# A change to a kernel

A Trainium2 kernel in Tile. Each change is traced through the code before it is run; then its result is given, and at the end why.

## The inputs

The reference program's inputs, by name, type and shape:

~~~text
x: float32 [4, 56, 56, 256]
L0_conv_wq: float32 [256, 256]
L0_conv_bq: float32 [256]
L0_conv_wk: float32 [256, 256]
L0_conv_bk: float32 [256]
L0_conv_wv: float32 [256, 256]
L0_conv_bv: float32 [256]
L0_conv_wo: float32 [256, 256]
L0_conv_bo: float32 [256]
L1_conv_global_feat: float32 [8, 256]
L1_conv_pos: float32 [8, 1024, 3]
L1_conv_W_adj: float32 [256, 256]
L1_conv_W_aff: float32 [256, 256]
L1_conv_b_aff: float32 [256]
L1_conv_ln_gamma: float32 [256]
L1_conv_ln_beta: float32 [256]
L2_conv_w_qkv: float32 [256, 768]
L2_conv_b_qkv: float32 [768]
L2_conv_w_proj: float32 [256, 256]
L2_conv_b_proj: float32 [256]
L2_conv_rpb0: float32 [4, 13, 13]
L2_conv_rpb1: float32 [4, 13, 13]
L3_conv_qkv_weight: float32 [768, 256]
L3_conv_qkv_bias: float32 [768]
L3_conv_proj_weight: float32 [256, 256]
L3_conv_proj_bias: float32 [256]
L3_conv_rel_bias_table: float32 [169, 8]
L3_conv_rel_index: int32 [2401]
~~~

## The kernel

This version passes the check below. Parts that the changes do not touch are left out, as marked.

~~~python
from contextlib import ExitStack
import numpy as np
import concourse.bass as bass
import concourse.tile as tile
from concourse import mybir
from concourse._compat import with_exitstack
from concourse.masks import make_identity
FP = mybir.dt.float32
I32 = mybir.dt.int32
AF = mybir.ActivationFunctionType
ALU = mybir.AluOpType
AX = mybir.AxisListType
PSUM = bass.MemoryType.PSUM
NIMG = 4
S = 56
T = S * S
C = 256
P = 128
CC = C // P
HD = 32
NH = 8
SCALE = HD ** -0.5
NCH = 7
CH = T // NCH
QT = 112
NT = T // QT
PAD = S + 6
KP = 2 * PAD
G2 = S // 2
WN = 49
WC = 8 * WN
# ... lines 32 to 38 left out
TR = 7
NB0 = S // TR
BT = TR * S
COLS = (0, 16, 28, 40, 56)
NTC = 4
# ... lines 44 to 51 left out
def row_runs(k0, nk, n):
    at = 0
    while at < nk:
        r, c = divmod(k0 + at, n)
        rows = (nk - at) // n if c == 0 else 1
        cols = n if c == 0 and rows else min(n - c, nk - at)
        rows = max(rows, 1)
# ... lines 59 to 68 left out
    out, at = {}, 0
# ... lines 70 to 78 left out
    out, at = {}, 0
# ... lines 80 to 85 left out
def _constants():
# ... lines 87 to 99 left out
    for (a, b), (y0, (x0, x1), (r0, nr), (c0, n), nk, second, at) in types.items():
# ... lines 101 to 110 left out
    rows = np.array([[1, 1], [0, 1], [1, 0]], f)
# ... lines 112 to 141 left out
def fused_blocks(ctx: ExitStack, tc: tile.TileContext, d: dict):
# ... lines 143 to 197 left out
    with tc.tile_pool(name="setup", bufs=1) as sp:
# ... lines 199 to 226 left out
        NR = 169
# ... lines 228 to 235 left out
        hot = sp.tile([P, 2, WN, 98], FP, name="hot")
# ... lines 237 to 253 left out
        for ty in range(4):
# ... lines 255 to 291 left out
    def attend(pool, width, head, units, po, sums):
        q, k, mask, v = units
# ... lines 294 to 307 left out
            at = pool.tile([KP, 4 * QT], FP, tag="at", name="at", bufs=3)
# ... lines 309 to 331 left out
    def out_project(w, bias, attn, g):
        for m in range(CC):
            pm = project(w, m * P, lambda h: attn[:, h, :], CH)
            xs = xT[:, m, g * CH:(g + 1) * CH]
# ... lines 336 to 338 left out
    def layer0():
        with tc.tile_pool(name="l0", bufs=1) as big, tc.tile_pool(name="l0w", bufs=2) as pool:
# ... lines 341 to 369 left out
            mask = m0.to_broadcast([QT, 2, 8 * PAD])
# ... lines 371 to 393 left out
    def layer1():
        with tc.tile_pool(name="l1", bufs=1) as big, tc.tile_pool(name="l1w", bufs=2) as pool:
# ... lines 396 to 447 left out
                    at = pool.tile([QT, 4 * QT], FP, tag="at", name="at1", bufs=3)
# ... lines 449 to 482 left out
    def layer2():
        with tc.tile_pool(name="l2", bufs=1) as big, tc.tile_pool(name="l2w", bufs=2) as pool:
# ... lines 485 to 489 left out
            def by_class(dst, src, act, first):
                rows = src.shape[1] // (2 * S)
# ... lines 492 to 537 left out
            for g in range(NCH):
# ... lines 539 to 549 left out
                for i in range(4):
# ... lines 551 to 582 left out
                    for head in range(4, 8, 2):
                        attend(pool, 8 * S, head, (
# ... lines 585 to 587 left out
                            [(u * QT, n, lambda h, slot=slot, n=n: v2[:n, a, b, slot, (h - 4) * HD:(h - 3) * HD])
                             for u, (slot, n) in enumerate(vt2)],
# ... lines 590 to 598 left out
    def layer3(store_rows):
        with tc.tile_pool(name="l3", bufs=1) as big, tc.tile_pool(name="l3w", bufs=2) as pool:
            gst = group_stats(big)
            for wr in range(8):
                rows = [(0, 7, 7 * wr + 3)] if wr < 7 else [(0, 4, S - 4), (4, 3, 0)]
                def pieces(win, h):
                    for i0, n, r0 in rows:
                        img = xT[:, h, r0 * S:(r0 + n) * S].rearrange("p (r c) -> p r c", c=S)
                        yield (win[:, 0:7, i0:i0 + n, :].rearrange("p w i j -> p i w j"),
                               img[:, :, 3:52].rearrange("p r (w j) -> p r w j", j=7))
                        yield win[:, 7, i0:i0 + n, 0:4], img[:, :, 52:56]
                        yield win[:, 7, i0:i0 + n, 4:7], img[:, :, 0:3]
# ... lines 611 to 633 left out
                sums = pool.tile([98, 4, NH], FP, tag="sums", name="sums3")
                ty = 2 * (wr == 7)
                for head in range(0, NH, 2):
# ... lines 637 to 646 left out
                    nc.vector.tensor_tensor(
                        lg[:, :, 0:3, :], sv[:, :, 0:3, :],
                        mk[:, ty].rearrange("p j (o k) -> p j o k", o=1).to_broadcast([98, 2, 3, 98]), ALU.add)
                    nc.vector.tensor_tensor(lg[:, :, 3, :], sv[:, :, 3, :], mk[:, ty + 1], ALU.add)
# ... lines 651 to 660 left out
                        at = pool.tile([98, WC], FP, tag="at", name="at3", bufs=3)
# ... lines 662 to 676 left out
                for _, n, r0 in rows:
                    store_rows(r0, n)
    for b in range(NIMG):
        def store_rows(r0, n):
            nc.sync.dma_start(out=out[b].rearrange("(h p) t -> p h t", p=P)[:, :, r0 * S:(r0 + n) * S],
                              in_=xT[:, :, r0 * S:(r0 + n) * S])
            if b + 1 < NIMG:
                load_rows(b + 1, r0, n)
        layer0()
# ... lines 686 to 689 left out
def direct_blocks(ctx: ExitStack, tc: tile.TileContext, d: dict, watch):
# ... lines 691 to 695 left out
    stream_of = [[d["x"][b] for b in range(NIMG)]]
    stream_of += [[dram.tile([C, T], FP, name=f"x{l}_{b}") for b in range(NIMG)] for l in range(1, 4)]
    stream_of += [[d["out"][b] for b in range(NIMG)]]
# ... lines 699 to 719 left out
        return ps.tile(shape, FP, tag=tag, name="ps_" + tag, bufs=bufs)
# ... lines 721 to 727 left out
    parts_of = [NCH, NB0, NCH, 2 * NSB]
    raw = [[const.tile([P, CC, n, 6], FP, name=f"st{l}_{b}") for b in range(NIMG)] for l, n in enumerate(parts_of)]
    stats, pending = {}, []
    seen_parts = {}
    def add_stats(l, b, i, x):
        if l < 4:
            for h in range(CC):
                nc.vector.bn_stats(out=raw[l][b][:, h, i, :], in_=x[:, h, :])
            seen_parts[l, b] = seen_parts.get((l, b), 0) + 1
# ... lines 737 to 762 left out
    def step_stats():
        if pending:
            pending.pop(0)()
    def known(l, b):
        while (l, b) not in stats:
            pending.pop(0)()
# ... lines 769 to 784 left out
    def value_tiles(v, a, c, n, xn, w, bias, dst):
# ... lines 786 to 788 left out
        mine = sizes[2 * a:2 * a + 2]
        for j, k in enumerate(mine):
# ... lines 791 to 794 left out
        for k in sorted(set(mine)):
            js = [j for j, kj in enumerate(mine) if kj == k]
# ... lines 797 to 808 left out
    def attend_quads(pool, units):
        def logits(w):
# ... lines 811 to 813 left out
            for u, (k, q, *_) in enumerate(w["pieces"]):
# ... lines 815 to 819 left out
            nc.scalar.activation(ev[1], s[1][:nk, :, :nu * nq], AF.Exp, accum_out=w.get("sum"))
            nc.vector.tensor_tensor(ev[0], s[0][:nk, :, :nu * nq], w["mask"].to_broadcast([nk, 2, nu * nq]), ALU.add)
            nc.scalar.activation(ev[0], ev[0], AF.Exp)
            nc.gpsimd.tensor_tensor(ev[1], ev[1], w["emask"].to_broadcast([nk, 2, nu * nq]), ALU.mult)
        def products(w):
            nk, nq = w["nk"], w["nq"]
            for k in range(2):
                for u, (_, _, v, start, stop) in enumerate(w["pieces"]):
# ... lines 828 to 832 left out
        held, done = None, no_step
        for w in units:
            logits(w)
            done()
            w["fill"]()
            if held:
                products(held)
                done = held["done"]
            held = w
        done()
        products(held)
        held["done"]()
    def attend_pairs(pool, units):
        def logits(w):
# ... lines 847 to 850 left out
            for i, (k, q, _) in enumerate(w["quads"]):
# ... lines 852 to 855 left out
            for a in range(2):
# ... lines 857 to 859 left out
                if a == 0:
                    nc.vector.tensor_tensor(parts(ev), parts(sv), w["mask"], ALU.add)
# ... lines 862 to 865 left out
                w["e"].append(e)
# ... lines 867 to 873 left out
        def products(w):
            nk, nq = w["nk"], w["nq"]
            for k in range(2):
                for i, (_, _, v) in enumerate(w["quads"]):
# ... lines 878 to 883 left out
                                start=(u == 0), stop=(u == 1 - k))
        held = None
        for w in units:
            logits(w)
            if held:
                both(held)
            w["fill"]()
            if held:
                products(held)
                held["done"]()
            held = w
# ... lines 895 to 906 stand in the diff
    hr = lambda j: slice(j * HD, (j + 1) * HD)
    def layer0(early, big, pool, brief):
        types, width = tile_types()
        xs, looks = {}, {}
        def load(r, held=xs, tag="x"):
            b, g = divmod(r, NCH)
            held[r] = brief.tile([P, CC, CH], FP, tag=tag, name="x0", bufs=3 if tag == "x" else 4)
            nc.sync.dma_start(out=held[r], in_=tokens_of(0, b, g * CH, CH))
        def first_look(r):
            add_stats(0, *divmod(r, NCH), looks.pop(r))
        q = {(0, i): brief.tile([P, CC, BT], FP, tag="q", name="q0", bufs=6) for i in range(3)}
        for r in (3, 4, 5, 6, 0, 1, 2):
            load(r, *(() if r < 3 else (looks, "xs")))
            if r < 3:
                add_stats(0, 0, r, xs[r])
            else:
                first_look(r)
# ... lines 924 to 934 left out
        vd = [dram.tile([T, C], FP, name=f"vd0_{b}") for b in range(NIMG)]
        xns, attns, ahead = {}, {}, []
        def prepare(r):
            c = r % NCH
            xn = xns[r] = brief.tile([P, CC, CH + P // 2], FP, tag="xn", name="xn0")
            x = xs.pop(r)
            at = left(c, CH)
            for h in range(CC):
                normalise(xn[:, h, at:at + CH], x[:, h, :], known(0, r // NCH), h)
            if at:
                end = left(c - 1, CH) + CH
                nc.scalar.copy(xn[:, :, :at], ahead[0][:, :, end - at:end])
            ahead[:] = [xn]
            if 3 < r + 2 < NIMG * NCH:
                load(r + 2)
        def project_rows(r):
            b, g = divmod(r, NCH)
            xn = xns.pop(r)
            at = left(g, CH)
            v = brief.tile([P, 4, C], FP, tag="v", name="v0", bufs=1)
            def values(a):
                value_tiles(v, a, g, CH, xn, wv, bv0, vd[b])
            def keys(m):
                pm = project(wk, m * P, lambda h: xn[:, h, at:at + CH], CH)
                rows = pm.rearrange("p (r c) -> p r c", c=S)
                for i in range(NTC):
                    c0, n = key_range(*COLS[i:i + 2])
                    dst = (kE if i in (0, NTC - 1) else kI)[:, m, i // 2, 8 * g:8 * (g + 1), :]
                    nc.scalar.activation(dst, rows[:, :, c0:c0 + n], AF.Identity, bias=bk0[:, m:m + 1])
            def queries(m):
                pm = project(wq, m * P, lambda h: xn[:, h, at:at + CH], CH)
                y = 8 * g
                while y < 8 * (g + 1):
                    i, y1 = y // TR, min((y // TR + 1) * TR, 8 * (g + 1))
                    if (b, i) not in q:
                        q[b, i] = brief.tile([P, CC, BT], FP, tag="q", name="q0", bufs=6)
                    nc.scalar.activation(q[b, i][:, m, (y - TR * i) * S:(y1 - TR * i) * S],
# ... lines 972 to 978 stand in the diff
            (r0, _), (x0, x1) = key_range(TR * g, TR * (g + 1)), COLS[t:t + 2]
            _, _, (_, nr), _, nk, second, at = types[ty]
            c0, n = key_range(x0, x1)
            nq = TR * (x1 - x0)
            kk = (kE if t in (0, NTC - 1) else kI)[:, :, t // 2].rearrange("p q r c -> p q (r c)")
            qq = q[b, g].rearrange("p q (r c) -> p q r c", c=S)[:, :, :, x0:x1]
            box = {}
            def gather():
                box["o"] = psum_tile("o", 2)
                box["v"] = pool.tile([P, 2, C], FP, tag="vp", name="vp0", bufs=3)
                src = vd[b][:, :]
                for u, k0 in enumerate((0, second)):
                    for p, y, x, rows, cols in row_runs(k0, nk, n):
                        nc.sync.dma_start(out=box["v"][p:p + rows * cols, u, :], in_=bass.AP(
                            src.tensor, src.offset + ((r0 + y) * S + c0 + x) * C, [[S * C, rows], [C, cols], [1, C]]))
            def finish():
                pv = box["o"][:, :4 * nq].rearrange("p (q k c) -> p q k c", q=CC, c=nq)
                rs = pool.tile([P, CC * QT], FP, tag="rs", name="rs0")[:, :CC * nq]
                rv = rs.rearrange("p (q c) -> p q c", q=CC)
                if ty == (1, 1):
                    nc.vector.reciprocal(rv, pv[:, :, 1, :])
                else:
                    nc.vector.tensor_tensor(
                        rv, pv[:, :, 1, :],
                        outside[:, 3 * ty[0] + ty[1]:3 * ty[0] + ty[1] + 1, :nq].to_broadcast([P, CC, nq]), ALU.add)
                    nc.vector.reciprocal(rv, rv)
                seen_by_row(pool, rs, NTC * r + t)
                nc.vector.tensor_tensor(
                    attns[r].rearrange("p q (r c) -> p q r c", c=S)[:, :, :, x0:x1],
                    pv[:, :, 0, :].rearrange("p q (r c) -> p q r c", c=x1 - x0),
                    rs.rearrange("p (q r c) -> p q r c", q=CC, c=x1 - x0), ALU.mult)
            def quad(hq):
                def keys(j, u):
                    k0 = r0 * n + u * second
                    return kk[hr(j), hq, k0:k0 + nk]
                return (keys, lambda j: qq[hr(j), hq],
                        lambda j, u: box["v"][:nk, u, (4 * hq + j) * HD:(4 * hq + j + 1) * HD])
            m = [m0t[:nk, a:a + 1, at:at + 2 * nq].rearrange("p (o i) c -> p o i c", o=1).to_broadcast([nk, 2, 2, 2 * nq])
                 for a in range(2)]
            return dict(quads=[quad(0), quad(1)], nk=nk, nq=nq, mask=m[0], emask=m[1], first=gather, done=finish,
                        o=lambda k, i: box["o"][:, (2 * i + k) * nq:(2 * i + k + 1) * nq])
        def project_out(r):
            b, g = divmod(r, NB0)
            x = pool.tile([P, CC, BT], FP, tag="xr", name="xr0")
            nc.sync.dma_start(out=x, in_=tokens_of(0, b, g * BT, BT))
            def step(m):
                pm = project(wo, m * P, lambda h: attns[r][:, h, :], BT)
                nc.vector.scalar_tensor_tensor(x[:, m, :], pm, bo0[:, m:m + 1], x[:, m, :], ALU.add, ALU.add)
                if m:
                    add_stats(1, b, g, x)
# ... lines 1029 to 1068 stand in the diff
        table = table_steps(*both)
        attend_pairs(pool, stream())
        for step in project_out(NIMG * NB0 - 1):
            step()
    def layer1(early, big, pool, late, next_layer):
        NB, REST = divmod(T, P)
        NC4 = NB // 4
        nonlocal m_bufs
        m_bufs = 1
        w_aff = weight(early, "waff", C)
        acc = big.tile([P, NB, C + 1], FP, name="acc")
# ... lines 1080 to 1086 left out
        def tokens(b, c, ps_a=ps_m):
# ... lines 1088 to 1091 left out
            def load():
                x = box["x0"] = early.tile([P, CC, 512], FP, tag="x", name="x1")
                if c < NC4:
                    nc.sync.dma_start(out=x[:, :, :n], in_=tokens_of(1, b, 4 * c * P, n))
                else:
                    for i in range(2):
                        nc.sync.dma_start(out=x[:, :, i * REST:(i + 1) * REST], in_=tokens_of(1, b, NB * P, REST))
                box["x"] = early.tile([P, CC, 512], FP, tag="xn", name="xn1")
# ... lines 1100 to 1103 left out
            def lengths():
# ... lines 1105 to 1107 left out
                for i, t in enumerate(tiles):
# ... lines 1109 to 1116 left out
            def values(i0):
# ... lines 1118 to 1134 left out
            return [load], [lambda h=h: normal(h) for h in range(CC)], [lambda: values(0), lengths] + [lambda i=i: values(i) for i in range(2, m, 2)] + [unit_length]
# ... lines 1136 to 1141 left out
        def logits(b, j, first, last):
            n = (last - first) * P
            s = psum_tile("s", 2)
            for h in range(CC):
                nc.tensor.matmul(s[:, :n], lhsT=xd[j][:, h, :], rhs=xnT[:, h, first * P:last * P],
# ... lines 1147 to 1155 left out
        def settle(tile):
            while open_tiles and open_tiles[0] <= tile:
                add = next((a for a in small if a[2] == -1), None)
# ... lines 1159 to 1161 left out
                else:
                    due.pop(0)[1]()
        def tick():
            nonlocal ticked
            ticked += 1
            if due and due[0][0] <= ticked:
                due.pop(0)[1]()
            elif ticks:
                ticks.pop(0)()
# ... lines 1171 to 1176 left out
        def rest_logits(q):
# ... lines 1178 to 1190 left out
            own = pool.tile([REST, REST], FP, tag="own", name="own", bufs=1)
            nc.scalar.activation(own, s[:REST, :REST], AF.Exp, scale=5.0)
            nc.gpsimd.tensor_tensor(own, own, offd[:REST, :REST], ALU.mult)
            return e, own
        def rest_transposed(e):
            at = pool.tile([P, 512], FP, tag="at", name="at1")
# ... lines 1197 to 1201 left out
        def rest_products(b, q, e, own, at):
            po = psum_tile("o", 2)
            for i in range(4):
# ... lines 1205 to 1210 left out
                for a in range(2):
                    nc.tensor.matmul(po[a * REST:(a + 1) * REST, :C + 1], lhsT=at[:, i * P + a * REST:i * P + (a + 1) * REST],
                                     rhs=xw[:, 8 * q + 4 * a + i, :], start=(i == 0), stop=(i == 3 and (a == 1 or own is None)))
                tick()
            if own is not None:
                nc.tensor.matmul(po[:REST, :C + 1], lhsT=own, rhs=xw[:REST, NB, :], start=False, stop=True)
# ... lines 1217 to 1220 left out
        def transposed(b, j, first, last, e):
            at = pool.tile([P, 512], FP, tag="at", name="at1")
            others = [i for i in range(first, last) if i != j]
            if others:
# ... lines 1225 to 1228 left out
                sl = slice((others[0] - first) * P, (last - first) * P)
                nc.scalar.copy(at[:, sl], pt[:, sl])
            return at
        def products(b, j, first, last, e, at):
            col = lambda i: slice((i - first) * P, (i - first + 1) * P)
            others = [i for i in range(first, last) if i != j]
# ... lines 1235 to 1243 left out
            rows = list(range(first, last))
            if first == j:
                by_row(rows.pop(0))
            for n, i in enumerate(others):
                by_column(i)
                if n:
                    by_row(rows.pop(0))
                tick()
            for i in rows:
                by_row(i)
        full = {}
        def residual(b, c):
            if (b, c) not in xr and c < NCH:
                if NCH * b + c >= 3:
                    b3, c3 = divmod(NCH * b + c - 3, NCH)
# ... lines 1259 to 1261 left out
            return xr.get((b, c))
        def finish(b, j):
            n = P if j < NB else REST
            if j < NB:
                if len(open_tiles) > 4:
                    settle(open_tiles[-5])
                open_tiles.append((b, j))
# ... lines 1269 to 1291 left out
            def leaky():
                nc.vector.scalar_tensor_tensor(y, y, 0.01, y, ALU.mult, ALU.max)
                if j < NB:
                    small.append((done + 3, add, -1))
            def add():
# ... lines 1297 to 1301 left out
                while t0 < j * P + n:
# ... lines 1303 to 1307 left out
                    full[b, c] = full.get((b, c), 0) + t1 - t0
# ... lines 1309 to 1319 left out
        units = []
        for b in range(NIMG):
            if b == 0:
                units += [(b, None, q) for q in range(2)]
            for j in range(NB):
                units += [(b, j, i, min(i + 4, NB)) for i in range(j, NB, 4)]
                if j == 0:
                    units.append((b, None, 2))
                if b + 1 < NIMG and 0 <= j - 20 < 2:
                    units.append((b + 1, None, j - 20))
        turn = iter(range(6 * (NC4 + 1)))
        fresh = [tokens(0, c, lambda: psum_tile(*(("v", 2), ("o", 2), ("t", 1), ("s", 2))[next(turn) % 4])) for c in range(NC4 + 1)]
        for c in range(2):
            fresh[c][0].pop()()
        for step in fresh[0][1]:
            step()
        for c in range(NC4 + 1):
            for step in (fresh[c + 1][1] if c < NC4 else []) + fresh[c][2]:
                step()
            if c + 2 <= NC4:
                fresh[c + 2][0].pop()()
        small, done = [], 0
        normals = {}
        def ready(chunk):
            for step in normals.pop(chunk, []):
# ... lines 1345 to 1347 left out
        def small_step():
            for i, (when, step, chunk) in enumerate(small):
                if when <= done:
                    small.pop(i)
# ... lines 1352 to 1354 left out
            step_stats()
# ... lines 1356 to 1360 left out
        def replace(b, c):
            if b < NIMG:
                for item in [a[2] for a in small if a[2] not in (None, -1)]:
                    now(item)
                (load,), normals[b, c], steps = tokens(b, c)
                load()
                ticks.extend([no_step] * 4 + normals[b, c])
                small[:0] = [(done + 12, step, (b, c)) for step in steps]
# ... lines 1369 to 1376 left out
        e = begin(units[0])
        for k, w in enumerate(units):
            b, j, first = w[:3]
            if first == j:
# ... lines 1381 to 1384 left out
                if (b, j) == (NIMG - 2, 8):
# ... lines 1386 to 1388 left out
            if k + 2 < len(units) and units[k + 2][1] == units[k + 2][2]:
                scaled(units[k + 2][1])
            ahead = begin(units[k + 1]) if k + 1 < len(units) else None
# ... lines 1392 to 1407 left out
    def layer2_ahead(early, held):
        xs = held["xs"] = {}
        def load(i):
            b, c = divmod(i, 2 * NSB)
            xs[i] = early.tile([P, CC, WC2], FP, tag="x", name="x2")
            nc.sync.dma_start(out=xs[i], in_=tokens_of(2, b, c * WC2, WC2))
        held["load"] = load
        load(0)
        held["w"] = weight(early, "wqkv2", 3 * C)
        bias = held["bias"] = early.tile([P, 4, w1 + w2], FP, name="bias2", bufs=1)
# ... lines 1418 to 1423 left out
    def layer2(held, big, pool, brief, last_steps):
        nonlocal m_bufs
        m_bufs = 2
        xs, load, w_qkv, bias = (held[n] for n in ("xs", "load", "w", "bias"))
# ... lines 1428 to 1434 left out
        vd = [dram.tile([T, C], FP, name=f"vd2_{b}") for b in range(NIMG)]
        def prepare(i):
            b, c = divmod(i, 2 * NSB)
            x = xs.pop(i)
            if i + 1 < NIMG * 2 * NSB:
                load(i + 1)
            xn = xns[i] = brief.tile([P, CC, 448], FP, tag="xn", name="xn2")
            at = left(c, WC2)
            for h in range(CC):
                normalise(xn[:, h, at:at + WC2], x[:, h, :], known(2, b), h)
            if at:
                end = left(c - 1, WC2) + WC2
                nc.scalar.copy(xn[:, :, :at], ahead[0][:, :, end - at:end])
            ahead[:] = [xn]
        def project_rows(i):
            b, c = divmod(i, 2 * NSB)
            xn = xns.pop(i)
            at = left(c, WC2)
            v = brief.tile([P, 4, C], FP, tag="v", name="v2", bufs=1)
            if c % 2 == 0 and i // 2 not in q:
                q[i // 2] = brief.tile([P, CC, 2 * WC2], FP, tag="q", name="q2", bufs=3)
            qc = q[i // 2][:, :, c % 2 * WC2:(c % 2 + 1) * WC2]
            def values(a):
                value_tiles(v, a, c, WC2, xn, w_qkv[:, :, 2 * C:], bv2, vd[b])
            def keys(m):
                pm = project(w_qkv, C + m * P, lambda h: xn[:, h, at:at + WC2], WC2)
                rows = pm.rearrange("p (r c) -> p r c", c=S)
                act = lambda o, i: nc.scalar.activation(o, i, AF.Identity, bias=bk2[:, m:m + 1])
                if m == 0:
                    for t in range(NTC):
                        c0, n = window_range(*COLS[t:t + 2], S)
                        dst = (kE if t in (0, NTC - 1) else kI)[:, t // 2]
                        act(dst[:, TR * c:TR * (c + 1), :], rows[:, :, c0:c0 + n])
                else:
                    for a in range(2):
                        r = (a - TR * c) % 2
                        i0 = (TR * c + r) // 2
                        i1 = i0 + (TR - r + 1) // 2
                        for t in range(2):
                            src = rows[:, r::2, 22 * t:22 * t + 34].rearrange("p i (j b) -> p b i j", b=2)
                            act(k2[:, a, t, :, i0:i1, :], src)
            def queries(m):
                pm = project(w_qkv, m * P, lambda h: xn[:, h, at:at + WC2], WC2)
                nc.scalar.activation(qc[:, m, :], pm, AF.Identity, bias=qbias[:, 1, m:m + 1], scale=SCALE)
            return [lambda f=f, m=m: f(m) for f in (values, keys, queries) for m in range(2)]
        def pair(r, m, i):
            im, g = divmod(r, NSB)
# ... lines 1482 to 1490 left out
            else:
                n, y, at0 = G2, g, w1
                a, b = divmod(i, 2)
# ... lines 1494 to 1496 left out
            _, ways, (_, nr), nc_, nk, second, at = (types2 if m else types1)[tile_type(y, n // TR), 0 if m else i % 2]
            at += at0
            r0 = window_range(TR * y, TR * y + TR, n)[0]
            nw = cols[0][1] - cols[0][0]
            nq = TR * nw
            qq = view(q[r])
            def gather():
# ... lines 1504 to 1506 left out
                for t in range(2):
# ... lines 1508 to 1512 left out
                    for u, k0 in enumerate((0, second)):
                        for p, ky, kx, rows, some in row_runs(k0, nk, nc_):
                            nc.sync.dma_start(out=box["v"][p:p + rows * some, t, u, :], in_=bass.AP(
                                src.tensor, src.offset + v0 + ky * sr + kx * sc, [[sr, rows], [sc, some], [1, P]]))
            def finish():
# ... lines 1518 to 1520 left out
                seen_by_row(pool, rs, NIMG * NB0 * NTC + 8 * r + 4 * m + i)
# ... lines 1522 to 1527 left out
                else:
                    for t, (x0, x1) in enumerate(cols):
                        nc.vector.tensor_tensor(dst[:, :, x0:x1], pv[:, t, 0, :].rearrange("p (r c) -> p r c", c=nw),
                                                rs[:, t * nq:(t + 1) * nq].rearrange("p (r c) -> p r c", c=nw), ALU.mult)
            def quad(t):
                def keys(j, u):
                    k0 = r0 * nc_ + u * second
                    return kk[t][hr(j), k0:k0 + nk]
                return keys, lambda j: qq[hr(j), :, cols[t][0]:cols[t][1]], lambda j, u: box["v"][:nk, t, u, hr(j)]
# ... lines 1537 to 1539 left out
            return dict(quads=[quad(0), quad(1)], nk=nk, nq=nq, mask=both(0), emask=both(2), first=gather, done=finish,
                        o=lambda k, t: box["o"][:, (2 * t + k) * nq:(2 * t + k + 1) * nq])
        def project_out(r):
            b, g = divmod(r, NSB)
            def step(y, m, box={}):
                c = 2 * g + y
                if m == 0:
                    box["x"] = pool.tile([P, CC, WC2], FP, tag="xr", name="xr2")
                    nc.sync.dma_start(out=box["x"], in_=tokens_of(2, b, c * WC2, WC2))
                x = box["x"]
                pm = project(w_p, m * P, lambda h: attns[r][:, h, y * WC2:(y + 1) * WC2], WC2)
                nc.vector.scalar_tensor_tensor(x[:, m, :], pm, bp2[:, m:m + 1], x[:, m, :], ALU.add, ALU.add)
                if m:
                    add_stats(3, b, c, x)
                    nc.sync.dma_start(out=tokens_of(3, b, c * WC2, WC2), in_=x)
            return [lambda m=m, y=y: step(y, m) for y in range(2) for m in range(CC)]
        def stream():
            n = NIMG * NSB
            for r in range(n):
                attns[r] = pool.tile([P, CC, 2 * WC2], FP, tag="attn", name="attn2")
                work = [[] for _ in range(8)]
                for y, i in enumerate((2 * r + 3, 2 * r + 4)):
                    if i < 2 * n:
                        v0, v1, k0, k1, q0, q1 = lazily(project_rows, i, 6)
                        for a, steps in enumerate(((v0, k0), (v1, q0), (k1,), (q1,))):
                            work[4 * y + a] += steps
                    if i + 1 < 2 * n:
                        work[4 * y + 3].append(lambda i=i: prepare(i + 1))
                if r:
                    for u, step in zip((2, 3, 6, 7), project_out(r - 1)):
                        work[u].append(step)
                for u in (1, 4, 5):
                    work[u].append(step_stats)
                for u, w in enumerate(pair(r, m, i) for i in range(4) for m in range(2)):
                    w["fill"] = lambda steps=work[u]: [f() for f in steps]
                    yield w
        prepare(0)
        for i in range(3):
            prepare(i + 1)
            for step in project_rows(i):
                step()
                if i and last_steps:
                    last_steps.pop(0)()
        for step in last_steps:
            step()
        attend_pairs(pool, stream())
        for step in project_out(NIMG * NSB - 1):
            step()
    m3d = dram.tile([98, 2, NH, 4, 98], FP, name="m3d")
    def table_steps(big, pool):
        NR, NQ = 169, 7
        idx = big.tile([P, WN, WN], I32, name="idx")
        nc.sync.dma_start(out=idx.rearrange("p a b -> p (a b)"), in_=d["relidx"].to_broadcast([P, WN * WN]))
        row = big.tile([P, 2], I32, name="row")
        nc.gpsimd.iota(row, pattern=[[P, 2]], base=0, channel_multiplier=1)
        rowf = big.tile([P, 2], FP, name="rowf")
        nc.vector.tensor_copy(rowf, row)
        tab = big.tile([P, 2, NH], FP, name="tab")
        nc.sync.dma_start(out=tab[:, 0], in_=d["table"][:P])
        nc.sync.dma_start(out=tab[:NR - P, 1], in_=d["table"][P:])
# ... lines 1600 to 1605 stand in the diff
            hot = pool.tile([P, 2, NQ * WN], FP, tag="hot", name="hot")
# ... lines 1607 to 1618 stand in the diff
            nc.vector.tensor_copy(base[:, :, q0:q0 + NQ], pt[:98, :NQ * NH].rearrange("p (q h) -> p h q", h=NH))
        def mask(ty):
            m = pool.tile([98, NH, 98], FP, tag="m3", name="m3")
            for w in range(2):
                sl = slice(w * WN, (w + 1) * WN)
                nc.vector.tensor_tensor(m[:, :, sl], base, t3[:, ty:ty + 1, sl].to_broadcast([98, NH, WN]), ALU.add)
            mv = m.rearrange("p (q j) k -> p q j k", j=4)[:, :, 2:4]
# ... lines 1626 to 1632 stand in the diff
        nc.vector.tensor_tensor(pos, pos, pos, ALU.mult)
        nc.vector.tensor_scalar(pos, pos, POS_MAX ** 2, 2 * SUM_MAX, ALU.is_gt, ALU.mult)
        nc.vector.tensor_reduce(watch[1][:, 2 * CC:2 * CC + 1], pos, AX.X, ALU.add)
        nc.vector.tensor_tensor(pos[:, :CC], adj, adj, ALU.mult)
        nc.vector.tensor_scalar(pos[:, :CC], pos[:, :CC], ADJ_MAX ** 2, 2 * SUM_MAX, ALU.is_gt, ALU.mult)
        nc.vector.tensor_reduce(watch[1][:, 2 * CC + 1:], pos[:, :CC], AX.X, ALU.add)
    def layer3(early, big, pool, brief):
        def image_rows(wr):
            return [(0, 7, 7 * wr + 3)] if wr < 7 else [(0, 4, S - 4), (4, 3, 0)]
        def transfer(l, r, x, out):
            b, wr = divmod(r, 8)
# ... lines 1644 to 1646 left out
        xs, xns, vs, qk, attns, ahead = {}, {}, {}, {}, {}, []
        vd = [dram.tile([T, C], FP, name=f"vd3_{b}") for b in range(NIMG)]
        def load(r):
            xs[r] = early.tile([P, CC, WC], FP, tag="x", name="x3")
            transfer(3, r, xs[r], 0)
        load(0)
        w_qkv = weight(early, "wqkv3", 3 * C)
        m3 = big.tile([98, 2, NH, 4 * 98], FP, name="m3l")
        nc.sync.dma_start(out=m3, in_=m3d.rearrange("p a h w k -> p a h (w k)"))
        w_p = weight(pool, "wp3", C)
        def parts(win, x):
            win = win.rearrange("p (w i j) -> p w i j", i=7, j=7)
            img = x.rearrange("p (r c) -> p r c", c=S)
            yield (win[:, 0:7].rearrange("p w i j -> p i w j"), img[:, :, 3:52].rearrange("p r (w j) -> p r w j", j=7))
            yield win[:, 7, :, 0:4], img[:, :, 52:56]
            yield win[:, 7, :, 4:7], img[:, :, 0:3]
        def prepare(r):
            x = xs.pop(r)
            if r + 1 < NIMG * 8:
                load(r + 1)
            c = r % 8
            xn = xns[r] = early.tile([P, CC, 448], FP, tag="xn", name="xn3", bufs=3)
            at = left(c, WC)
            for h in range(CC):
                for w, xv in parts(xn[:, h, at:at + WC], x[:, h, :]):
                    normalise(w, xv, known(3, r // 8), h)
            if at:
                end = left(c - 1, WC) + WC
                nc.scalar.copy(xn[:, :, :at], ahead[0][:, :, end - at:end])
            ahead[:] = [xn]
        def project_rows(r):
            at = left(r % 8, WC)
            xn = xns.pop(r)[:, :, at:at + WC]
            qT = pool.tile([P, CC, WC], FP, tag="q", name="q3")
            kT = pool.tile([P, CC, WC], FP, tag="k", name="k3")
            qk[r] = qT, kT
            def keys(m):
                pm = project(w_qkv, C + m * P, lambda h: xn[:, h, :], WC)
                nc.scalar.activation(kT[:, m, :], pm, AF.Identity, bias=bk3[:, m:m + 1])
            def queries(m):
                pm = project(w_qkv, m * P, lambda h: xn[:, h, :], WC)
                nc.scalar.activation(qT[:, m, :], pm, AF.Identity, bias=qbias[:, 2, m:m + 1], scale=SCALE)
            return [lambda f=f, m=m: f(m) for m in range(2) for f in (keys, queries)]
        def gather(r):
            b, c = divmod(r, 8)
            vs[r] = pool.tile([98, 4, C], FP, tag="v", name="v3")
            nc.sync.dma_start(out=vs[r], in_=vd[b][c * WC:(c + 1) * WC, :].rearrange("(k p) c -> p k c", p=98))
        def values(r):
            b, c = divmod(r, 8)
            xn = xns[r]
            v = pool.tile([P, 4, C], FP, tag="vt", name="vt3", bufs=1)
            def step(a):
                value_tiles(v, a, c, WC, xn, w_qkv[:, :, 2 * C:], bv3, vd[b])
                if a == 0 and r:
                    gather(r - 1)
                if a and r == NIMG * 8 - 1:
                    gather(r)
            return [lambda a=a: step(a) for a in range(2)]
        def quad(r, hq):
            b, wr = divmod(r, 8)
# ... lines 1707 to 1723 left out
            i = 2 * (NIMG * 8 + r) + hq
            return dict(pieces=[piece(u) for u in range(4)], nk=98, nq=98, width=WC, mask=mk[:, 0:2, :],
                        emask=mk[:, 2:4, :], sum=watch[2][:98, i:i + 1], o=output, first=no_step, done=finish)
        def project_out(r):
            x = pool.tile([P, CC, WC], FP, tag="xr", name="xr3")
            transfer(3, r, x, 0)
            def step(m):
                pm = project(w_p, m * P, lambda h: attns[r][:, h, :], WC)
                pr = pool.tile([P, WC], FP, tag="pr", name="pr3")
                nc.scalar.activation(pr, pm, AF.Identity, bias=bp3[:, m:m + 1])
                for w, xv in parts(pr, x[:, m, :]):
                    nc.gpsimd.tensor_tensor(xv, xv, w, ALU.add)
                if m:
                    transfer(4, r, x, 1)
            return [lambda m=m: step(m) for m in range(CC)]
        def stream():
            n = NIMG * 8
            for r in range(n):
                attns[r] = pool.tile([P, CC, WC], FP, tag="attn", name="attn3", bufs=3)
                rows = lazily(project_rows, r + 1, 4) if r + 1 < n else []
                ahead_values = lazily(values, r + 2, 2) if r + 2 < n else []
                out = project_out(r - 2) if r > 1 else []
                for hq in range(CC):
                    steps = out[hq:hq + 1] + rows[2 * hq:2 * hq + 2] + ahead_values[hq:hq + 1]
                    if hq and r + 3 < n:
                        steps.append(lambda r=r: prepare(r + 3))
                    steps.append(step_stats)
                    w = quad(r, hq)
                    w["fill"] = lambda steps=steps: [f() for f in steps]
                    yield w
        prepare(0)
        prepare(1)
        for r in range(2):
            for step in values(r):
                step()
        for step in project_rows(0):
            step()
        prepare(2)
        attend_quads(pool, stream())
        for r in range(NIMG * 8 - 2, NIMG * 8):
            for step in project_out(r):
                step()
    E = mybir.EngineType
    def run(l, layer, fixed, kinds):
        nonlocal ps
        with ExitStack() as pools:
            own = [pools.enter_context(pool_of(l, k)) for k in kinds]
            ps = pools.enter_context(tc.tile_pool(name=f"dpsum{l}", bufs=2, space=PSUM, reuse_waits="tile"))
            if fixed:
                pools.enter_context(tc.manual_schedule(engines=fixed))
            return layer(own)
# ... lines 1775 to 1781 stand in the diff
        last_steps = run(1, lambda own: layer1(*own, late, lambda: layer2_ahead(early, held)), {E.PE, E.DVE}, range(3))
        run(2, lambda own: layer2(held, *own, last_steps), None, range(1, 4))
    run(3, lambda own: layer3(*own), {E.PE, E.DVE, E.Activation, E.Pool}, range(4))
def unsafe(tc, pool, watch, flag):
    nc = tc.nc
    n = len(watch)
    t = pool.tile([P, n + 2], FP, name="bounds")
    for i, w in enumerate(watch):
        nc.vector.tensor_reduce(t[:, i:i + 1], w, AX.X, ALU.add)
    nc.vector.tensor_tensor(t[:, :n], t[:, :n], t[:, :n], ALU.mult)
# ... lines 1792 to 1798 left out
def _bias2(rpb, n):
    types, width = window_types(n)
    m = np.full((P, 4, width), NEG, np.float32)
    for y1, tiles, (r0, _), nc_, nk, second, at in types.values():
        for x1, x2 in tiles:
            qr, qc = np.divmod(np.arange(TR * (x2 - x1)), x2 - x1)
            y, x, c0 = y1 + qr, x1 + qc, window_range(x1, x2, n)[0]
            y0, x0 = np.clip(y - 3, 0, n - 7), np.clip(x - 3, 0, n - 7)
            for u, k0 in enumerate((0, second)):
                kr, kc = np.divmod(k0 + np.arange(nk), nc_)
# ... lines 1809 to 1815 left out
def _arrays(i):
# ... lines 1817 to 1819 left out
    g["x"] = f(np.asarray(i["x"]).reshape(NIMG, T, C).transpose(0, 2, 1))
# ... lines 1821 to 1838 left out
    g["table"] = f(i["L3_conv_rel_bias_table"])
    g["relidx"] = f(np.asarray(i["L3_conv_rel_index"]).reshape(1, WN * WN))
    g.update(_constants())
    return g
def _build(arrays):
# ... lines 1844 to 1847 left out
    d["out"] = nc.dram_tensor("out_x", (NIMG, C, T), FP, kind="ExternalOutput").ap()
    with tile.TileContext(nc) as tc:
        with tc.tile_pool(name="flag", bufs=1) as pool:
            flag = pool.tile([1, 1], I32, name="flag")
            with tc.tile_pool(name="watch", bufs=1) as wp:
                watch = [wp.tile([P, n], FP, name=f"watch{n}") for n in (WC, 2 * CC + 2, 4 * NIMG * 8, 2 * NIMG * NB0 * NTC)]
# ... lines 1854 to 1861 left out
def kernel(**inputs):
    from concourse.bass_utils import run_bass_kernel_spmd
# ... lines 1864 to 1867 left out
    return np.ascontiguousarray(y.transpose(0, 2, 1)).reshape(NIMG, S, S, C)
~~~

## The check

Each version is built for the chip and then run in the instruction-level simulator with its race detector on. The run must end, and the outputs must be finite and agree with the reference within bounds. A version can fail by a data race, a semaphore race, a deadlock, NaN or inf, wrong values, a read of memory that it has not written, or a refusal by the build. The simulator fills memory that was never written with NaN and refuses most reads of bytes that still belong to an earlier tile. Tile gives a tile its slot at its first write; tiles of one tag take their slots in the order in which the code first writes them, while other ready work may be reordered; a deadlock over slots is found when the kernel is built.

## Change 1, to the kernel above

~~~diff
--- before.py
+++ after.py
@@ -895,12 +895,6 @@
         both(held)
         products(held)
         held["done"]()
-    def spread(units, steps):
-        n = len(units)
-        for i, w in enumerate(units):
-            mine = steps[i * len(steps) // n:(i + 1) * len(steps) // n]
-            w["fill"] = lambda mine=mine: [f() for f in mine]
-            yield w
     def lazily(make, i, n):
         made = []
         return [lambda k=k: (made or made.extend(make(i)), made[k]()) for k in range(n)]
@@ -972,7 +966,7 @@
                                          pm[:, (y - 8 * g) * S:(y1 - 8 * g) * S],
                                          AF.Identity, bias=qbias[:, 0, m:m + 1], scale=SCALE)
                     y = y1
-            return [lambda f=f, m=m: f(m) for f in (values, keys, queries) for m in range(2)]
+            return [lambda f=f, m=m: f(m) for f, m in ((values, 0), (keys, 0), (values, 1), (queries, 0), (keys, 1), (queries, 1))]
         def pair(r, t):
             b, g = divmod(r, NB0)
             ty = (tile_type(g, NB0), tile_type(t, NTC))
@@ -1029,40 +1023,52 @@
                     nc.sync.dma_start(out=tokens_of(1, b, g * BT, BT), in_=x)
             return [lambda m=m: step(m) for m in range(CC)]
         def stream():
-            n = NIMG * NCH
+            n, nb = NIMG * NCH, NIMG * NB0
             rows = []
-            for c in range(2, n):
-                rows += lazily(project_rows, c, 6)
-                rows.append(lambda c=c: prepare(c + 1) if c + 1 < n else None)
+            for c in range(3, n):
+                steps = lazily(project_rows, c, 6)
+                steps.insert(2, lambda c=c: prepare(c + 1) if c + 1 < n else None)
+                rows += steps
             look_at = {}
             for b in range(NIMG - 1):
                 for i in range(NCH):
                     look_at.setdefault(NB0 * b + min(i // 2 + (b == 0), 3), []).append((b + 1) * NCH + i)
+            def needed(r):
+                b, g = divmod(min(r + 1, nb - 1), NB0)
+                last = min(TR * (g + 1) + 3, S)
+                c = next(c for c in range(NCH) if c == NCH - 1 or (c + 1) * CH // P * P >= last * S)
+                return max(min(len(rows), len(rows) * (r + 1) // (nb - 1)), 7 * (b * NCH + c - 2))
             gone = 0
-            for r in range(NIMG * NB0):
+            for r in range(nb):
                 b, g = divmod(r, NB0)
-                to = min(len(rows), (7 * (7 * r + 12)) // 8)
-                steps, gone = rows[gone:to], to
-                steps += [lambda i=i: first_look(i) for i in sorted(looks)]
-                steps.append(lambda r=r: [load(i, looks, "xs") for i in look_at.get(r + 1, [])])
-                for i in range(3 if g > 3 or g == 0 else 0):
-                    steps.insert(2 * i, step_stats)
+                to = needed(r)
+                work = [rows[gone + (to - gone) * u // NTC:gone + (to - gone) * (u + 1) // NTC] for u in range(NTC)]
+                gone = to
+                for u, i in enumerate(sorted(looks)):
+                    work[u].append(lambda i=i: first_look(i))
+                work[3].append(lambda r=r: [load(i, looks, "xs") for i in look_at.get(r + 1, [])])
+                for u in (0, 2, 3) if g > 3 or g == 0 else ():
+                    work[u].insert(0, step_stats)
                 if r:
-                    steps += table[:3]
-                    if len(table) in (1, 2, 3):
-                        steps.append(tables.close)
-                    del table[:3]
-                    at = (len(steps) + 1) // 2
-                    steps[at:at] = project_out(r - 1)
+                    for u in range(3):
+                        if table:
+                            work[u].append(table.pop(0))
+                            if not table:
+                                work[u].append(tables.close)
+                    for u, step in zip((2, 3), project_out(r - 1)):
+                        work[u].append(step)
                 attns[r] = pool.tile([P, CC, BT], FP, tag="attn", name="attn0")
-                yield from spread([pair(r, t) for t in range(NTC)], steps)
+                for u in range(NTC):
+                    w = pair(r, u)
+                    w["fill"] = lambda steps=work[u]: [f() for f in steps]
+                    yield w
         for r in range(3):
             prepare(r)
             if r == 0:
                 load(3)
-            if r < 2:
-                for step in project_rows(r):
-                    step()
+            for step in project_rows(r):
+                step()
+        prepare(3)
         check_sizes(pool)
         tables = ExitStack()
         both = [tables.enter_context(tc.tile_pool(name=f"t{n}", bufs=n, side="right", reuse_waits="tile")) for n in (1, 2)]
@@ -1600,6 +1606,7 @@
         t3 = big.tile([98, 4, 98], FP, name="t3")
         nc.sync.dma_start(out=t3, in_=d["c_m3"])
         base = big.tile([98, NH, WN], FP, name="base")
+        held = {}
         def look_up(q0):
             idxf = pool.tile([P, NQ, WN], FP, tag="idxf", name="idxf")
             nc.vector.tensor_copy(idxf, idx[:, q0:q0 + NQ, :])
@@ -1607,12 +1614,17 @@
             for a, n in ((0, P), (1, NR - P)):
                 nc.vector.tensor_scalar(hot[:n, a, :], idxf[:n].rearrange("p q k -> p (q k)"),
                                         rowf[:n, a:a + 1], None, ALU.is_equal)
+            held[q0] = hot
+        def rows_of(q0):
+            hot = held[q0]
             pb = ps_m()
             for a, n in ((0, P), (1, NR - P)):
                 nc.tensor.matmul(pb[:NH, :NQ * WN], lhsT=tab[:n, a, :], rhs=hot[:n, a, :], start=(a == 0), stop=(a == 1))
-            tb = pool.tile([NH, NQ, 98], FP, tag="tb", name="tb")
+            tb = held[q0] = pool.tile([NH, NQ, 98], FP, tag="tb", name="tb")
             for w in range(2):
                 nc.vector.tensor_copy(tb[:, :, w * WN:(w + 1) * WN], pb[:NH, :NQ * WN].rearrange("p (q k) -> p q k", k=WN))
+        def turn(q0):
+            tb = held.pop(q0)
             pt = ps_m()
             for q in range(NQ):
                 nc.tensor.transpose(pt[:98, q * NH:(q + 1) * NH], tb[:, q, :], ident[:NH, :NH])
@@ -1626,7 +1638,7 @@
             nc.scalar.activation(mv, mv, AF.Exp)
             for pair in [3] if ty % 2 else range(3):
                 nc.sync.dma_start(out=m3d[:, ty // 2, :, pair, :], in_=m)
-        return [lambda q=q: look_up(q) for q in range(0, WN, NQ)] + [lambda ty=ty: mask(ty) for ty in range(4)]
+        return [lambda f=f, q=q: f(q) for q in range(0, WN, NQ) for f in (look_up, rows_of, turn)] + [lambda ty=ty: mask(ty) for ty in range(4)]
     def check_sizes(pool):
         pos = pool.tile([P, d["pos"].shape[1]], FP, name="pos")
         nc.sync.dma_start(out=pos, in_=d["pos"])
@@ -1775,7 +1787,7 @@
     def pool_of(l, k):
         return tc.tile_pool(name=f"d{l}" + ("e", "", "w", "l")[k], bufs=(2, 1, 2, 2)[k],
                             side="right" if l % 2 else "left", reuse_waits="tile")
-    run(0, lambda own: layer0(*own), None, range(4))
+    run(0, lambda own: layer0(*own), {E.PE, E.DVE}, range(4))
     with pool_of(2, 0) as early, ExitStack() as ends:
         late = ends.enter_context(pool_of(1, 3))
         held = {}
~~~

### Trace

1. The hunks, in order.
 - `spread` is removed.
 - `project_rows` of layer 0 returns values 0, keys 0, values 1, queries 0, keys 1, queries 1.
 - `stream` starts its rows at chunk 3, inserts `prepare(c + 1)` at place 2, adds `needed`, and fills four lists per block. Among the tags touched: `x`, `xs`, `xn`, `v`, `q`, `attn`, plus `kE`, `kI` and DRAM `vd`.
 - The prologue projects chunks 0 to 2 and prepares 3.
 - `look_up` is split into `look_up`, `rows_of` and `turn`, with tiles passed through `held`. Tags `hot` and `tb`, and PSUM from `ps_m`.
 - `table_steps` returns 25 steps.
 - Layer 0 now runs with PE and DVE in written order.

2. Removal of `spread`. In the printed code its caller was the layer 0 stream. The streams of layers 2 and 3 assign `w["fill"]` themselves. The new stream binds `steps=work[u]` as a default argument, so no late binding mixes the lists.

3. Size of the work list. Chunks 3 to 27 give 25 * 7 = 175 entries. Chunk c occupies 7(c-3) to 7(c-3)+6, so finishing chunk c needs 7(c-2) entries, which is the floor in `needed` with c taken over all images.
 - r=0: block 1 ends at row 17, 952 tokens. Chunk 2 gives 1344 // 128 * 128 = 1280, so the floor is 0; the even share is 175 // 31 = 5.
 - r=1: 1344 tokens, chunk 3 (1792), floor 7, share 11.
 - r=4: 2520 tokens, chunk 5 (2688), floor 21, share 28.
 - r=7: next image, 560 tokens, chunk 1 of image 1, floor 42, share 45.
 - r=23: floor 7 * (21 + 1 - 2) = 140, above the share 135.
 - r=29: floor 175. r=30 and r=31: 175.
 The values never fall, so no slice runs backwards and none is lost.

4. Is everything that block r+1 reads emitted before its logits? `attend_pairs` calls `logits(w)`, then `both(held)`, then `w["fill"]()`. All four fills of block r precede the first logits of block r+1. The floor uses whole 128-token groups because the last part of a chunk is carried over to the next, so `vd` rows are covered, and key and query rows with them. Block 0 needs 10 rows; the prologue projects 24. `pair(r, u)` looks up `q[b, g]` when it is called, after those fills, so the key exists and both halves of it are written.

5. Could keys of the next image overwrite rows still to be read? `kE` and `kI` hold 56 rows and serve each image in turn. Chunk 7 writes rows 0 to 7 from entry 29, inside r=5 (28 to 32). Block 5 of image 0 reads from about row 32. In r=6 chunk 8 starts at 35, writing rows 8 to 15, while block 6 reads from about 39. In r=15 the list reaches 91, the end of chunk 15, rows up to 15 of image 2, while block 15 reads near 46. In r=22 image 3 is in its first chunks. Emission order keeps the old reads before the new writes, and Tile orders them from there.

6. Slots of `q`, six. r=0 reaches entry 4, `queries(0)` of chunk 3, rows 24 to 31: tiles 3 and 4. Live: 0 to 4, five. r=2: 2 to 5, four. r=3: 3 to 6, four. r=5: tiles 5, 6, 7 and two of image 1, five. r=23: tile 23 and three of image 3, four. The row lead shrinks from about 30 as r rises. Six slots are never exceeded, so a fixed PE never waits for a tile whose reader comes later.

7. Slots of `xn`, two (the brief pool has `bufs` 2). `prepare(c + 1)` now stands between `keys(0)` and `values(1)` of chunk c. Its tile takes the slot of chunk c-1, whose readers all ended with chunk c-1's `queries(1)`, earlier. It copies the tail from `ahead[0]`, which is chunk c's tile and still held. In the prologue, `prepare(3)` takes chunk 1's slot after `project_rows(1)`. `v` has one slot: `values(1)` of chunk c comes before `values(0)` of c+1. That closes.

8. Loads. `prepare(r)` pops `xs[r]` and loads r+2 when 3 < r+2. Chunk 3 is loaded explicitly after `prepare(0)`, 4 by `prepare(2)`, 5 by `prepare(3)`. Three `x` slots hold r, r+1 and r+2, and no pop meets a missing key.

9. Is `known(0, 1)` reached before its seven statistics exist? Looks of image 1 are loaded at the ends of r=0, 1, 2 in groups 2, 2, 3 and taken at r=1, 2, 3; tag `xs` has four slots. `prepare(7)` is entry 23, in r=4 (22 to 27). `prepare(14)` is entry 72, in r=12, and image 2's looks end at r=11. `prepare(21)` is entry 121; `needed(20)` is 119, so it falls in r=21, after r=19. At most three looks exist per block, within the four lists. If the order had failed, `pending.pop(0)` would meet an empty list; it does not.

10. `attns`, two slots. Block r-1's last `finish` runs within unit 0 of block r, after that unit's fill. `project_out(r - 1)` sits in units 2 and 3, after it. The write of `attns[r + 1]` starts in unit 1 of block r+1, after those reads of `attns[r - 1]`. The two residual tiles turn over in the same rhythm.

11. Table steps. 7 * 3 + 4 = 25. Three per block from r=1 give 24 by r=8; the 25th is taken at r=9, unit 0, with `tables.close` appended behind it once. `look_up` stores `hot`; `rows_of` reads it and replaces the entry by `tb`; `turn` pops that. Steps run in list order, so each key exists. `hot` is written on 128 and 41 partitions and the matmuls read exactly those. `tb` gets both halves before the transposes. Each `ps_m` tile is used inside one step. `base` is complete after the seventh `turn`, before any `mask`.

12. The fixed engines. Could PE or DVE in written order wait on something later? Steps 6 to 10 show each reused slot's last reader written before the new first write for the tags `q`, `xn`, `v`, `x`, `xs` and `attn`. The `o` tile is created in `gather` and freed in `finish` at the same rhythm for every unit; where `first` is called is in a left-out line. The Trainium skill's PSUM page asks for bank-level guarding between engines; Tile supplies those dependencies, and the fixed order removes none. New operands are the old ones on the old engines, and no pool size grows.

13. Weighing. The riskiest new access is a block's read of keys, queries and `vd` rows under the new schedule; the floor in `needed` closes it, with `q` at five of six slots at most. The remaining exposure is a slot cycle under the fixed PE and DVE order through left-out lines. The printed lines show no fault, so a pass is expected.

Verdict before the run: it passes the check (chance of passing: 77 in 100).

### Result

The version passed the check. It also gave the right result on a Trainium2 chip.

## Why change 1 passed

A near version read memory that it had not written, or went out of bounds:

~~~text
RuntimeError: Attempt to read data for sbuf tensor q0_6493 (id: 785) accessed memory that's potentially conflicting with
  - q0_4594 (line 964, id: 564)
~~~

From that version to this one:

~~~diff
--- before.py
+++ after.py
@@ -1038,5 +1038,5 @@
                 last = min(TR * (g + 1) + 3, S)
                 c = next(c for c in range(NCH) if c == NCH - 1 or (c + 1) * CH // P * P >= last * S)
-                return max(min(len(rows), len(rows) * (r + 1) // (nb - 1)), 7 * (b * NCH + c - 3) + 6)
+                return max(min(len(rows), len(rows) * (r + 1) // (nb - 1)), 7 * (b * NCH + c - 2))
             gone = 0
             for r in range(nb):
~~~

The easiest place to break was the count of work steps that must be written before the next block's logits. Each chunk has seven entries: `steps.insert(2, ...)` puts `prepare` third, so `queries(1)` is the last. A block whose query rows lie in chunk c therefore needs all seven, and `7 * (b * NCH + c - 2)` counts them. This rule comes from the code.

The near version's `7 * (b * NCH + c - 3) + 6` is one less and drops exactly `queries(1)`, the `m=1` half of the chunk's eight query rows. Recounted, the even share hides this up to block 15 and at blocks 19 and 20; blocks 16 to 18 lack the entry but do not read its rows. For block 21 (image 2, rows 35 to 41, c = 5) the share is 118, the near floor 118 and the present floor 119. Entry 118 is `queries(1)` for rows 40 to 47, so rows 40 and 41 of that half are missing when the logits read `q`.

The message fits: the read of `q0_6493` meets bytes of `q0_4594`, an earlier tile of the same tag. Block 21 as the first failure is likely; the message does not name the block.

With all seven entries counted, every fill of a block is written before the next block's `logits(w)`, so both halves exist. The run passed in the simulator and also gave the right result on a Trainium2 chip.

The trace in hindsight. The deciding work is in steps 3 and 4: the floor 7(c-2), and fills that precede the next block's logits. Step 13 names the same access.

Step 6 is false in "The row lead shrinks from about 30 as r rises": from r=0 to r=5 the lead is 32, 25, 26, 27, 28, 29 rows. The count of at most five live `q` tiles stands.

Step 9 rested on left-out lines of `add_stats`, and step 12 on the left-out place where `first` is called. The pass settles, for this version, the doubt about a slot cycle under the fixed PE and DVE order.

To carry over. When a step is inserted into the middle of a per-chunk work list, recount which entry is now last and check that the floor counts it before the next reader. Test blocks where the even share does not already cover that entry.
